# A change to a kernel

A Trainium2 kernel in raw Bass. Each change is traced through the code before it is run; then its result is given, and at the end why.

## The inputs

From the reference program:

~~~python
kernel_name = 'mk_flamingo_gated_d2_seqx_r8_1b9f37'
~~~

The reference program's inputs, by name, type and shape:

~~~text
x: float32 [16, 128, 256]
ctx_1024: float32 [16, 128, 128]
mask_BxS2_bf1: bool [16, 128]
g_xattn: float32 [2]
g_ffn: float32 [2]
L0_xattn_Wq: float32 [256, 2048]
L0_xattn_Wk: float32 [128, 2048]
L0_xattn_Wv: float32 [128, 2048]
L0_xattn_Wo: float32 [2048, 256]
L0_xattn_gq: float32 [128]
L0_xattn_gk: float32 [128]
L0_ffn_gate_W_packed: int32 [2048, 128]
L0_ffn_gate_scales: float32 [2048, 8]
L0_ffn_up_W_packed: int32 [2048, 128]
L0_ffn_up_scales: float32 [2048, 8]
L0_ffn_down_W_packed: int32 [256, 1024]
L0_ffn_down_scales: float32 [256, 64]
L1_xattn_Wq: float32 [256, 2048]
L1_xattn_Wk: float32 [128, 1024]
L1_xattn_Wv: float32 [128, 1024]
L1_xattn_Wo: float32 [2048, 256]
L1_ffn_W_router: float32 [8, 256]
L1_ffn_W_sgate: float32 [1, 256]
L1_ffn_Ws_gate_up: float32 [256, 1408]
L1_ffn_Ws_down: float32 [704, 256]
L1_ffn_We_gate_up: float32 [8, 256, 352]
L1_ffn_We_down: float32 [8, 176, 256]
~~~

## The kernel

This version passes the check below. Parts that the changes do not touch are left out, as marked.

~~~python
from contextlib import ExitStack
import concourse.bass as bass
from concourse import mybir
F32 = mybir.dt.float32
F32R = mybir.dt.float32r
I32 = mybir.dt.int32
U8 = mybir.dt.uint8
F8 = mybir.dt.float8e3
ALU = mybir.AluOpType
ACT = mybir.ActivationFunctionType
AX = mybir.AxisListType
P = 128
B = 16
D = 256
KD = D // P
H = 16
GB = 4
G = B // GB
N = GB * P
QH = 4
NQ = H // QH
EPS = 1e-5
MASKED = -float(2 ** 100)
SKV = 8
I_SH, I_MOE, E = 704, 176, 8
NF0 = 2048
def f32(ap):
    return ap.bitcast(F32)
class Core:
    def __init__(self, nc, ctx):
        self.nc, self.ctx = nc, ctx
        self.x = self.sb("x_sb", [P, B, D])
        self.ident = self.sb("ident", [P, P])
        self.gates = self.sb("gates", [P, 4])
        self.half = self.sb("half", [P, 16])
        self.bn, self.mv, self.rstd = self.sb("bn", [P, GB, 6]), self.sb("mv", [P, 7, GB]), self.sb("rstd", [P, GB])
        self.bank = [ctx.enter_context(nc.psum_tensor(f"bank{i}", [P, N], F32)) for i in range(8)]
        self.sems = []
        self.x_loaded = self.sem("x_loaded_first"), self.sem("x_loaded_rest")
    def sem(self, name):
        self.sems.append(self.nc.alloc_semaphore(name))
        return self.sems[-1]
    def recycle_semaphores(self, kept):
        self.nc.clear_and_free_semaphores([s for s in self.sems if s not in kept])
        self.sems = list(kept)
        self.nc.all_engine_barrier()
    def sb(self, name, shape, dt=F32):
        return self.ctx.enter_context(self.nc.sbuf_tensor(name, shape, dt))
    def two_views(self, name, shape, ctx):
        offset = (self.nc.sbuf_base + 31) // 32 * 32
        rounded = ctx.enter_context(self.nc.sbuf_tensor(f"{name}_lo", shape, F32R))
        return self.nc.alloc_sbuf_tensor_at(f"{name}_raw", shape, F32, offset=offset), rounded
def three_pass(nc, out, w, x, start, stop):
    nc.tensor.matmul(out, w[0], x[0], start=start, stop=False)
    nc.tensor.matmul(out, w[0], x[1], start=False, stop=False)
    return nc.tensor.matmul(out, w[1], x[0], start=False, stop=stop)
class TokenNorm:
    def __init__(self, nc, core, name, tiles=None):
        self.nc, self.core = nc, core
        self.bn, self.mv, self.rstd = tiles or (core.bn, core.mv, core.rstd)
        self.stats_ready, self.halves_ready, self.moments_ready, self.rstd_ready = self.sems = [
            core.sem(f"{n}_{name}") for n in ("stats_ready", "halves_ready", "moments_ready", "rstd_ready")]
# ... lines 63 to 77 left out
    def root(self, pool, m):
        pool.wait_ge(self.moments_ready, m + 1)
        self.nc.gpsimd.tensor_tensor(self.rstd[:, :], self.mv[:, 1, :], self.core.half[:, 0:GB], ALU.pow).then_inc(self.rstd_ready, 1)
    def normalise(self, dve, m, xn, ready):
        dve.wait_ge(self.rstd_ready, m + 1)
        for b in range(GB):
            last = self.nc.vector.tensor_scalar(xn[:, b, :], flat(self.core.x[:, bass.ds(m * GB + b, 1), :]), self.mv[:, 0, b:b + 1],
                                                self.rstd[:, b:b + 1], ALU.subtract, ALU.mult)
        last.then_inc(ready, 1)
def credit(name):
    return {"k_summed": 2, "pc_ready": 1, "out_read": 1}.get(name, 0)
def flat(ap):
    return ap.rearrange("p a b -> p (a b)")
class EarlyWeights:
    def __init__(self, nc, core, offset, a):
        def at(name, shape, first):
            return nc.alloc_sbuf_tensor_at(name, shape, F32, offset=offset + 4 * first)
        self.v, self.k, self.o = at("v_early", [P, SKV * P], 0), at("k_early", [P, SKV * P], SKV * P), at("o_early", [P, H, D], 2 * SKV * P)
        self.ctx = at("ctx_early", [P, B, P], 2 * SKV * P + H * D)
        self.loaded = {n: core.sem(f"{n}_early_loaded") for n in "vkoc"}
        self.a = a
    def load(self, sp):
        a = self.a
        sp.dma_start(self.v[:, :], a["L1_xattn_Wv"]).then_inc(self.loaded["v"], 16)
        sp.dma_start(self.k[:, :], a["L1_xattn_Wk"]).then_inc(self.loaded["k"], 16)
        sp.dma_start(self.ctx[:, :, :], a["ctx_1024"].rearrange("b s c -> s b c")).then_inc(self.loaded["c"], 16)
        sp.dma_start(self.o[:, :, :], a["L1_xattn_Wo"].rearrange("(h d) e -> d h e", d=P)).then_inc(self.loaded["o"], 16)
def prepare_attention(nc, core, layer, Wq, Wk, Wv, Wo, w, a, early, norm):
# ... lines 106 to 110 left out
    with ExitStack() as ctx:
        def sb(name, shape, dt=F32):
            return ctx.enter_context(nc.sbuf_tensor(f"{name}_p{layer}", shape, dt))
        def sem(name):
            return core.sem(f"{name}_p{layer}")
# ... lines 116 to 139 left out
        def is_product(n):
            return units[n][0] in ("vo", "m")
        def before(n):
            return sum(is_product(k) == is_product(n) for k in range(n))
        with nc.Block() as block:
# ... lines 145 to 167 left out
                def _(pool):
                    nc.gpsimd.memset(core.ident[:, :], 0.0).then_inc(zeroed, 1)
                    nc.gpsimd.memset(core.half[:, :], -0.5).then_inc(made, 1)
                    pool.wait_ge(zeroed, 1)
                    nc.gpsimd.affine_select(out=core.ident[:, :], in_=core.ident[:, :], compare_op=ALU.not_equal,
                                            fill=1.0, base=0, pattern=[[-1, P]], channel_multiplier=1).then_inc(ident_made, 1)
                    pool.wait_ge(made, 1)
                    pool.wait_ge(raw_hi, 2)
                    nc.gpsimd.tensor_tensor(w["q"][1][:, 1, :], q_raw[:, 1, :], f32(w["q"][0][:, 1, :]), ALU.subtract)
            else:
                @block.gpsimd
                def _(pool):
                    norm.root(pool, 0)
# ... lines 181 to 219 left out
            def target(kind, i, part):
                if kind == "vo":
                    return flat(w["vo"][part][:, 2 * i:2 * i + 2, :])
                return w["q"][part].rearrange("p k (h c) -> p h k c", c=P)[:, 2 * i:2 * i + 2, :, :]
            def bank_view(n, kind):
                return core.bank[n % 8][:, :].rearrange("p (h k c) -> p h k c", h=2, k=KD) if kind == "m" else core.bank[n % 8][:, :]
            @block.scalar
            def _(act):
# ... lines 228 to 230 left out
                for n, (kind, i) in enumerate(units):
                    if layer == 0 and units[n] in as_loaded:
                        k = as_loaded.index(units[n])
                        act.wait_ge(loaded_q[k], 16)
                        nc.scalar.activation(w["q"][0][:, k, :], q_raw[:, k, :], ACT.Copy).then_inc(raw_hi, 1)
# ... lines 236 to 250 left out
            def _(dve):
# ... lines 252 to 265 left out
                for n, (kind, i) in enumerate(units):
                    if not is_product(n):
                        continue
                    if layer == 0 and units[n] == as_loaded[0]:
                        dve.wait_ge(raw_hi, 1)
                        nc.vector.tensor_tensor(w["q"][1][:, 0, :], q_raw[:, 0, :], f32(w["q"][0][:, 0, :]), ALU.subtract)
# ... lines 272 to 274 left out
                if layer == 0:
                    dve.wait_ge(raw_hi, KD + 1)
                    nc.vector.tensor_tensor(w["k"][1][:, :], k_raw[:, :], f32(w["k"][0][:, :]), ALU.subtract)
def quad_order(layer, j):
    text = """
        K0 S1 Kc0 X0 EX0 Sm1 W0 R0 Kq0 K1 K2 W1 Rp0 K3 EX1 Kc1 Kq1 Kc2 Kr0 Kc3 X1 T0 R1 Th0 Kq2 S2 Kr1 Tl0 Kq3
        Q0 C0 Rp1 T1 Q1 Kr2 S3 Qv0 Kr3 Sm2 Ch0 KN0 QT0 Cl0 Th1 Qv1 KH0 Qq0 W2 EX2 Sm3 QTc0 Tl1 Q2 R2 Qr0 EX3 C1
        Rp2 Qq1 QT1 Qv2 Q3 Ch1 R3 Qr1 T2 QTc1 Cl1 Qv3 Qq2 Qr2 KT0 Th2 KH1 Tl2 CT0 KTc0 W3 KH2 KT1 Rp3 QT2 C2 Qq3
        KH3 LNA0 KTc1 E0 QTc2 Ch2 E1 T3 KT2 Th3 KTc2 KT3 KTc3 Qp0 Qp1 Qp2 Cl2 QT3 Tl3 QTc3 LNB0 C3 Qr3 Ch3
        CT1 Cl3 Qp3 CN0 S4 Sm4""" if layer == 0 else """
        X0 X1 NX0 NX1 EX0 S1 Sm1 Q0 R0 Rp0 Qc0 EX1 W0 LNA0 NA0 RQ0 Q1 R1 Rp1 W1 T0 S2 Th0 Tl0 RT0 RQ1 W2 C0 T1 W3 S3 Sm2 Qc1 EX2 R2 Rp2
        Th1 Tl1 Ch0 Cl0 RK0 RL0 C1 Sm3 E0 T2 E1 Ch1 Cl1 Th2 Tl2 PL0 EX3 Q2 Q3 R3 Rp3 SC0 SC1 Qc2 LNB0 NB0 RS0 Qc3 C2 Ch2 Cl2 T3 Th3 Tl3
        S4 Sm4 C3 SC2 SC3 Ch3 Cl3 CN0"""
    only = {"LNA": 2, "LNB": 2, "X": 3, "CT": 2, "CN": NQ - 1, "E": NQ, "NA": 1, "NB": 1, "NX": 2, "RT": 2, "RL": 2, "RS": 2,
            "RQ": 3, "RK": 3, "PL": 3, "SC": 3}
    order = []
    for word in text.split():
        name, i = word.rstrip("01234"), int(word[-1])
        if only.get(name, j) == j:
            order.append((name, i % GB, j + i // GB))
    return order
ROUTE = ("SR", "NA", "NB", "NX", "RT", "RL", "RS", "RQ", "RK", "PL", "SC")
NEXT = ("LNA", "LNB", "X", "CT", "CN")
PROJ = ("K", "Kc", "Kq", "Kr", "KN", "KH", "KT", "KTc", "Q", "Qc", "Qv", "Qq", "Qr", "Qp", "QT", "QTc")
RING = ("X", "CT", "K", "Q", "KT", "QT", "SR", "NX", "RT", "RK", "XF")
DRAINED = {"Kc": "K", "Qc": "Q", "Qv": "Q", "KTc": "KT", "QTc": "QT", "RL": "RT", "PL": "RK"}
def orders_of(layer):
    def each(j, *names):
        return [(name, i, j) for i in range(4) for name in names]
    pre = NQ - 1
    start = [("LNA", 0, pre)] if layer == 0 else []
    start += [("LNB", 0, pre)]
    if layer == 0:
        start += [("CT", 0, pre), ("CT", 1, pre)] + [("K", 0, pre), ("Kc", 0, pre), ("K", 1, pre), ("Kc", 1, pre), ("Kq", 0, pre), ("Kr", 0, pre), ("K", 2, pre), ("Kc", 2, pre),
                                                    ("Kq", 1, pre), ("Kr", 1, pre), ("K", 3, pre), ("Kc", 3, pre)] + [(n, i, pre) for i in (2, 3) for n in ("Kq", "Kr")]
    start += [("X", 0, pre), ("X", 1, pre)]
    if layer == 0:
        start += [("KN", 0, pre)] + each(pre, "KH") + [("Q", 0, pre), ("Qv", 0, pre)]
        for i in range(4):
            start += [("Q", i + 1, pre)] * (i < 3) + [("Qq", i, pre), ("QT", i, pre), ("QTc", i, pre), ("Qr", i, pre), ("Qp", i, pre)]
            start += [("Qv", i + 1, pre)] * (i < 3)
        start += each(pre, "KT", "KTc")
    else:
        start += each(pre, "Q", "Qc") + [("SR", 0, pre)]
    start += [("S", 0, NQ), ("Sm", 0, NQ), ("CN", 0, pre)]
    start += [s for s in quad_order(layer, NQ) if s[0] not in ("W", "E") and s[0] not in ROUTE]
    body = [s for j in range(1, NQ + 1) for s in quad_order(layer, j)]
    last = [s for j in range(1, NQ) for s in quad_order(layer, j)
            if s[0] not in NEXT and not (j == NQ - 1 and s[0] in PROJ) and s[2] < NQ]
    if layer == 1:
        for i, behind in ((0, ("Tl", 2, NQ - 1)), (1, ("Cl", 2, NQ - 1))):
            last.insert(last.index(behind) + 1, ("SH", i, NQ))
    if layer == 0:
        last += [("LNF", 0, NQ)] + each(NQ, "W")
    else:
        last += [("SH", 2, NQ), ("W", 0, NQ), ("XF", 0, NQ), ("SH", 3, NQ), ("W", 1, NQ), ("XF", 1, NQ), ("W", 2, NQ), ("SH", 4, NQ), ("W", 3, NQ), ("SH", 5, NQ)]
    last += [("E", 0, NQ), ("E", 1, NQ)]
    return {"start": start, "plain": [s for s in body if s[0] not in ROUTE], "body": body, "last": last}
def attention(nc, core, layer, w, a, gate_up, norm, norm_after, packed, router):
    L = layer
    ctx_dram = a["ctx_1024"]
    with ExitStack() as ctx:
        def sb(name, shape, dt=F32):
            return ctx.enter_context(nc.sbuf_tensor(f"{name}_a{L}", shape, dt))
        def pair(name, shape):
            return [sb(f"{name}_{p}", shape, F32R) for p in ("hi", "lo")]
        sems = {}
        def sem(name):
            if name not in sems:
                sems[name] = core.sem(f"{name}_a{L}")
            return sems[name]
        q = sb("q", [P, 2, QH, N])
        probs = sb("probs", [P, 2, QH, P])
        pt = pair("pt", [P, QH * P])
        pc = pair("pc", [P, 2, GB, QH, P])
        xt = w["xt"] if L == 1 else pair("xt", [P, KD, N])
        cn = pair("cn", [P, GB, P])
        ctx_raw = sb("ctx_raw", [P, GB, P])
# ... lines 353 to 372 left out
        root = float(P) ** -0.5
        def out_of(b):
            return out_bank[b // 2][:, b % 2 * D:(b % 2 + 1) * D]
        def quads(g, j):
            return g * NQ + j
        def nth(per, m, i):
            return m * per + (i + 1)
        def round_of(name, g, j):
            if name in PROJ:
                return quads(g, j + 1)
            if name in NEXT:
                return g + 1
            if name in ROUTE:
                return max(g - 1, 0)
            if name == "E":
                return g
            return quads(g, j)
        per = {"X": 2, "CT": 2, "K": 4, "Q": 4, "KT": 4, "QT": 4, "NX": 2, "SR": 1, "RT": 1, "RK": 1, "XF": 2}
        filled = {n: sem(f"{n.lower()}_filled") for n in per if n not in ROUTE and n != "XF"}
        released = {"X": sem("x_split"), "CT": sem("ct_split"), "K": sem("k_copied"), "KT": sem("kt_copied"),
                    "Q": sem("q_tok_copied" if L == 0 else "q_copied"), "QT": sem("q_copied")}
        orders = orders_of(L)
        rings = {}
        for part, order in orders.items():
# ... lines 397 to 416 left out
        with nc.Block() as block:
            @block.sync
            def _(sp):
                def load(g):
                    src = ctx_dram[bass.ds(g * GB, GB)].rearrange("b s c -> s b c")
                    sp.dma_start(ctx_raw[:, :, :], src).then_inc(sem("ctx_loaded"), 16)
# ... lines 423 to 425 left out
                with sp.Fori(1, G) as g:
                    sp.wait_ge(sem("cn_ready"), g)
                    load(g)
                sp.wait_ge(filled["Q"], 4 * G * NQ)
                if L == 0:
                    packed.load(sp)
# ... lines 432 to 434 left out
            def _(pe):
                def bank_free(part, g, step):
                    ring, slots = rings[part]
                    at = ring.index(step)
                    if at < 2 and part == "start":
                        return proj_bank[slots[step]]
                    before, gb = (ring, g) if at >= 2 else (rings["body"][0], g - 1)
                    n, i, j = before[at - 2]
                    pe.wait_ge(released[n], nth(per[n], round_of(n, gb, j), i))
                    return proj_bank[slots[step]]
                def step(part, g, name, i, j):
# ... lines 446 to 464 left out
                    elif name == "K":
                        if i % 2 == 0:
                            pe.wait_ge(sem("ct_split"), nth(2, g + (j + 1) // NQ, i // 2))
                        t = (j + 1) % NQ
                        cols = slice(t * QH * P, (t + 1) * QH * P)
                        last = three_pass(nc, bank[:, :], [c[:, i, :] for c in ct], [k[:, cols] for k in w["k"]], True, True)
                    elif name == "Q":
                        if i == 0:
                            pe.wait_ge(sem("x_split"), nth(2, g + (j + 1) // NQ, 1))
                        h = (j + 1) % NQ * QH + i
                        cols = slice((j + 1) % NQ * QH * P, ((j + 1) % NQ + 1) * QH * P)
                        for k in range(KD if L == 0 else 0):
                            last = three_pass(nc, bank[:, :], [a[:, k, i * P:(i + 1) * P] for a in xt], [a[:, k, cols] for a in w["q"]],
                                              k == 0, k == KD - 1)
                        for k in range(KD if L == 1 else 0):
                            last = three_pass(nc, bank[:, :], [a[:, k, h * P:(h + 1) * P] for a in w["q"]], [a[:, k, :] for a in xt],
                                              k == 0, k == KD - 1)
                    elif name == "KT":
# ... lines 483 to 489 left out
                    elif name == "S":
# ... lines 491 to 495 left out
                        if L == 1:
                            batch = (g + j // NQ) * GB + i
                            bias = w["bias"][:, bass.ds(batch * P, P)].unsqueeze(1).to_broadcast([P, QH, P])
                            nc.tensor.matmul(bank[:, :], w["bias_row"][:, :], bias, start=True, stop=False)
                            keys = w["ctx_t"][:, bass.ds(batch * P, P)]
                        for h in range(QH):
                            last = nc.tensor.matmul(bank[:, h * P:(h + 1) * P], q[:, j % 2, h, i * P:(i + 1) * P],
                                                    kt[:, i, h * P:(h + 1) * P] if L == 0 else keys, start=L == 0, stop=L == 0 or h == QH - 1)
                        last.then_inc(sem("s_filled"), 1)
                        return
# ... lines 506 to 509 left out
                        last.then_inc(sem("t_filled"), 1)
                        return
                    elif name == "C":
                        if i == 0 and j == NQ:
                            pe.wait_ge(sem("cn_ready"), g + 2)
                        pe.wait_ge(sem("pt_ready"), nth(4, m, i))
                        pe.wait_ge(sem("pc_ready"), m * 4 + i + credit("pc_ready"))
                        last = three_pass(nc, c_bank[:, :], [a[:, i, :] for a in cn], [a[:, :] for a in pt], True, True)
                        last.then_inc(sem("c_filled"), 1)
                        return
                    elif name == "W":
                        if i == 0:
                            pe.wait_ge(sem("pc_ready"), nth(4, m - 1, GB - 1) + credit("pc_ready"))
                        if i == 0 and j == 1:
                            pe.wait_ge(sem("out_read"), 2 * g + credit("out_read"))
                        hh = (j - 1) * QH + i
                        for b in range(GB):
                            last = three_pass(nc, out_of(b), [a[:, (j - 1) % 2, b, i, :] for a in pc], [a[:, hh, :] for a in w["vo"]],
                                              hh == 0 and b % 2 == 0, hh == H - 1 and b % 2 == 1)
                        last.then_inc(sem("w_done"), 1)
                        return
                    else:
                        return
                    last.then_inc(filled[name], 1)
                step.engine = pe
                walk(step)
            @block.scalar
            def _(act):
                def step(part, g, name, i, j):
                    m = round_of(name, g, j)
                    fill = DRAINED.get(name, name)
                    bank = proj_bank[rings[part][1][(fill, i, j)]] if (fill, i, j) in rings[part][1] else None
                    if name in ROUTE:
                        router.scalar_step(act, name, m, i, bank)
                    elif name == "XF":
                        gate_up.tokens_hi(act, 0, i, bank)
                    elif name == "SH":
                        act.wait_ge(sem("s_filled"), 4 * G * NQ)
                        gate_up.weights_hi(act, i)
                    if name in ("X", "CT", "KTc", "Qc", "QTc"):
                        act.wait_ge(filled[fill], nth(per[fill], m, i))
                    if name == "X":
                        nc.scalar.activation(xt[0][:, i, :], bank[:, :], ACT.Copy).then_inc(sem("x_hi_ready"), 1)
# ... lines 553 to 564 left out
                    elif name == "Kq":
                        act.wait_ge(sem("k_summed"), nth(4, m, i) - 2 + credit("k_summed"))
                        act.wait_ge(sem("k_copied"), nth(4, m, i))
                        nc.scalar.activation(k_sq[:, i % 2, :], k_raw[:, i, :], ACT.Square).then_inc(sem("k_squared"), 1)
# ... lines 569 to 578 left out
                    elif name == "Ch":
                        act.wait_ge(sem("c_filled"), nth(4, m, i))
                        nc.scalar.activation(flat(pc[0][:, j % 2, i, :, :]), c_bank[:, :], ACT.Copy).then_inc(sem("pc_hi_ready"), 1)
                    elif name == "CN":
                        if L == 0:
# ... lines 584 to 592 left out
            def _(dve):
                def step(part, g, name, i, j):
# ... lines 595 to 628 left out
                    elif name == "KN":
                        dve.wait_ge(sem("k_summed"), nth(4, m, GB - 1) + credit("k_summed"))
                        nc.vector.tensor_scalar(k_ss[:, :], k_ss[:, :], P * EPS, None, ALU.add).then_inc(sem("k_ss_ready"), 1)
                    elif name == "Qr":
# ... lines 633 to 637 left out
                    elif name == "Sm":
                        dve.wait_ge(sem("s_filled"), nth(4, m, i))
                        nc.vector.tensor_reduce(nmax[:, i % 2, :], s_bank[i % 2][:, :].rearrange("p (h s) -> p h s", s=P), AX.X, ALU.max,
                                                negate=True).then_inc(sem("max_ready"), 1)
                        if L == 0 and i == 0:
                            dve.wait_ge(sem("q_norm_ready"), nth(4, m, QH - 1))
                        dve.wait_ge(sem("max_ready"), nth(4, m, i))
# ... lines 645 to 648 left out
                        last.then_inc(sem("bias_ready"), 1)
                    elif name == "R":
                        dve.wait_ge(sem("exp_done"), nth(4, m, i))
                        nc.vector.reciprocal(rden[:, i % 2, :], den[:, i % 2, :]).then_inc(sem("rden_ready"), 1)
                    elif name == "Tl":
                        dve.wait_ge(sem("pt_hi_ready"), nth(4, m, i))
                        nc.vector.tensor_tensor(pt[1][:, :], t_bank[:, :], f32(pt[0][:, :]), ALU.subtract).then_inc(sem("pt_ready"), 1)
                    elif name == "Cl":
                        dve.wait_ge(sem("pc_hi_ready"), nth(4, m, i))
                        hi, lo = (flat(c[:, j % 2, i, :, :]) for c in pc)
                        nc.vector.tensor_tensor(lo, c_bank[:, :], f32(hi), ALU.subtract).then_inc(sem("pc_ready"), 1)
                    elif name == "CN":
                        if L == 1:
                            dve.wait_ge(sem("ctx_loaded"), m * 16 + 16)
                            mask = w["mask_col"][:, bass.ds(m * GB, GB)].unsqueeze(2).to_broadcast([P, GB, P])
                            nc.vector.tensor_tensor(cm[:, :, :], ctx_raw[:, :, :], mask, ALU.mult).then_inc(sem("ctx_masked"), 1)
                        dve.wait_ge(sem("cn_hi_ready"), m + 1)
                        src = ctx_raw if L == 0 else cm
                        nc.vector.tensor_tensor(flat(cn[1][:, :, :]), flat(src[:, :, :]), f32(flat(cn[0][:, :, :])),
                                                ALU.subtract).then_inc(sem("cn_ready"), 1)
                    elif name == "E":
                        dve.wait_ge(sem("w_done"), g * H + H)
                        here = flat(core.x[:, bass.ds(g * GB + 2 * i, 2), :])
                        nc.vector.scalar_tensor_tensor(out=here, in0=out_bank[i][:, :], scalar=core.gates[:, L:L + 1], in1=here,
                                                       op0=ALU.mult, op1=ALU.add).then_inc(sem("out_read"), 1)
                for first in ["pc_ready", "out_read"] + (["k_summed"] if L == 0 else []):
                    dve.sem_inc(sem(first), credit(first))
                step.engine = dve
                walk(step)
            @block.gpsimd
            def _(pool):
                def step(part, g, name, i, j):
                    m = round_of(name, g, j)
                    if name in ROUTE:
                        router.gpsimd_step(pool, name, m, i, None)
                    elif name == "LNF":
                        norm_after.root(pool, 0)
                    elif name == "LNA":
                        norm.root(pool, m)
                    elif name == "Rp":
                        pool.wait_ge(sem("rden_ready"), nth(4, m, i))
                        scale = rden[:, i % 2, :].unsqueeze(2).to_broadcast([P, QH, P])
                        nc.gpsimd.tensor_tensor(probs[:, i % 2, :, :], probs[:, i % 2, :, :], scale, ALU.mult).then_inc(sem("probs_scaled"), 1)
# ... lines 692 to 705 left out
def flamingo(nc, a, out):
    with ExitStack() as whole:
# ... lines 708 to 710 left out
        for layer in range(2):
# ... lines 712 to 715 left out
            else:
                whole.enter_context(nc.sbuf_tensor("router_space", [P, ROUTER_SPACE // 4], F32))
                router = Router(nc, core, a, shared_space)
            home = (nc.sbuf_base + 31) // 32 * 32
            with ExitStack() as ctx:
                def pair(name, shape):
                    return [ctx.enter_context(nc.sbuf_tensor(f"{name}_{p}{layer}", shape, F32R)) for p in ("hi", "lo")]
                def sb(name, shape, dt=F32):
                    return ctx.enter_context(nc.sbuf_tensor(f"{name}{layer}", shape, dt))
                if layer == 0:
                    w = {"q": pair("wq", [P, KD, H * P]), "vo": pair("wvo", [P, H, D])}
                    w["k"] = pair("wk", [P, H * P])
                    w["gain"] = sb("gain", [P, 1])
                else:
                    w = {"vo": pair("wvo", [P, H, D])}
                    gate_up = SharedFront(nc, core, router)
                    w["q"], w["xt"] = pair("wq", [P, KD, H * P]), pair("xt_a", [P, KD, N])
# ... lines 733 to 748 left out
class PackedWeights:
    BLOCK = 32
    CODE_BITS = 0xB8 - 256 << 24
    W = 3 * P
    def __init__(self, nc, core, a, offset):
        self.nc, self.a = nc, a
        def at(name, shape, dt=F32):
            tile = nc.alloc_sbuf_tensor_at(f"{name}_dq", shape, dt, offset=self.end)
            self.end += 4 * int(shape[1] if len(shape) == 2 else shape[1] * shape[2] * shape[3])
            return tile
        self.end = offset
        self.words = at("words", [P, NF0 // P, 3, P], I32)
        self.scale_raw = at("scale_raw", [P, 3 * P])
        self.scale = at("scale", [P, NF0 // P, 3, 8])
        self.loaded = core.sem("packed_loaded")
    def load(self, sp):
        a = self.a
        def rows(v):
            return v.rearrange("(t p) c -> p t c", p=P)
        for m, name in enumerate(("gate", "up")):
            sp.dma_start(self.words[:, :, m, :], rows(a[f"L0_ffn_{name}_W_packed"])).then_inc(self.loaded, 16)
            sp.dma_start(self.scale_raw[:, m * P:(m + 1) * P].rearrange("p (t c) -> p t c", c=8), rows(a[f"L0_ffn_{name}_scales"])).then_inc(self.loaded, 16)
        for e in range(KD):
            sp.dma_start(self.words[:, :, 2, e * (P // 2):(e + 1) * (P // 2)],
                         a["L0_ffn_down_W_packed"][e * P:(e + 1) * P].rearrange("p (t c) -> p t c", c=P // 2)).then_inc(self.loaded, 16)
        sp.dma_start(self.scale_raw[:, 2 * P:3 * P].rearrange("p (e c) -> p e c", e=KD),
                     a["L0_ffn_down_scales"].rearrange("(e p) c -> p e c", p=P)).then_inc(self.loaded, 16)
    LOADS = 7
# ... lines 777 to 780 left out
        def at(name, shape, *kinds):
            tiles = [nc.alloc_sbuf_tensor_at(f"{name}_{view}", shape, dt, offset=self.end) for view, dt in kinds]
            self.end += 4 * shape[1] * shape[2]
            return tiles
# ... lines 785 to 792 left out
    def load(self, dma, a):
        dma.dma_start(self.ws_raw[:, :, :], a["L1_ffn_Ws_gate_up"].rearrange("(k c) n -> c k n", c=P)).then_inc(self.loaded, 16)
        for k in range(KD):
            dma.dma_start(self.we_raw[:, k, :].rearrange("p (e n) -> p e n", e=E),
                          a["L1_ffn_We_gate_up"][:, k * P:(k + 1) * P, :].rearrange("e c n -> c e n")).then_inc(self.loaded, 16)
    def columns(self, i):
        return [slice(half * I_SH + i * P, half * I_SH + min((i + 1) * P, I_SH)) for half in range(2)]
    def xt_of(self, part, k, m):
        return self.xt[part][:, m, k * N:(k + 1) * N]
    def transpose_tokens(self, m, k, bank):
        for b in range(GB):
            last = self.nc.tensor.transpose(bank[:, b * P:(b + 1) * P], self.router.pay[:, m * GB + b, k * P:(k + 1) * P], self.core.ident[:, :])
        last.then_inc(self.filled, 1)
    def tokens_hi(self, act, m, k, bank):
        act.wait_ge(self.filled, 2 * m + k + 1)
        self.nc.scalar.activation(self.xt_of(0, k, m), bank[:, :], ACT.Copy).then_inc(self.x_hi_ready, 1)
    def tokens_lo(self, dve, m, k, bank):
        dve.wait_ge(self.x_hi_ready, 2 * m + k + 1)
        self.nc.vector.tensor_tensor(self.xt_of(1, k, m), bank[:, :], f32(self.xt_of(0, k, m)), ALU.subtract).then_inc(self.released, 1)
    def weights_hi(self, act, i):
        if i == 0:
            act.wait_ge(self.loaded, 16 * 3)
        for cols in self.columns(i):
            self.nc.scalar.activation(self.ws[0][:, :, cols], self.ws_raw[:, :, cols], ACT.Copy).then_inc(self.ws_hi, 1)
    def weights_lo(self, dve, i):
        for half, cols in enumerate(self.columns(i)):
            dve.wait_ge(self.ws_hi, 2 * i + half + 1)
            last = self.nc.vector.tensor_tensor(self.ws[1][:, :, cols], self.ws_raw[:, :, cols], f32(self.ws[0][:, :, cols]), ALU.subtract)
        last.then_inc(self.ws_split, 1)
def feed_forward(nc, core, early, norm, packed):
    NT = NF0 // P
    LAG = 2
    with ExitStack() as ctx:
        def sb(name, shape, dt=F32):
            return ctx.enter_context(nc.sbuf_tensor(f"{name}_f0", shape, dt))
        def pair(name, shape):
            return [sb(f"{name}_{p}", shape, F32R) for p in ("hi", "lo")]
        sems = {}
        def sem(name):
            if name not in sems:
                sems[name] = core.sem(f"{name}_f0")
            return sems[name]
# ... lines 835 to 839 left out
        def xt_of(part, k, m):
            return xt[part][:, bass.ds((m * KD + k) * N, N)]
# ... lines 842 to 848 left out
        out_bank, misc, g_bank, u_bank = core.bank[0:2], core.bank[2:4], core.bank[4:6], core.bank[6:8]
        def out_of(b):
            return out_bank[b // 2][:, b % 2 * D:(b % 2 + 1) * D]
        ahead = {3: ["LNA 0"], 5: ["LNB 0"], 7: ["X 0", "X 1"]}
        late = {10: ["LNA 0"], 12: ["LNB 0"], 14: ["X 0", "X 1"]}
        def steps(*words, groups=0):
            return [(word.split()[0], int(word.split()[1]), groups) for word in words]
        def dequantised(i):
            return steps(*([f"CO {i + 4}"] if i + 4 < NT else []), *([f"VA {i + 3}"] if i + 3 < NT else []),
                         *([f"DG {i + 2}", f"DD {i + 2}"] if i + 2 < NT else []))
        def group_order(finish, prepare):
            rest = ["FLUSH 0"] + [f"D {i}" for i in range(NT - LAG, NT)]
            order = []
            for i in range(NT):
                order += steps(f"GU {i}") + (steps(*rest, groups=-1) if finish and i == 0 else [])
                order += steps("E 1", groups=-1) if finish and i == 1 else []
                order += steps(f"A {i}")
                order += steps("E 0", groups=-1) if finish and i == 0 else []
                order += [] if finish else dequantised(i)
                order += steps(f"D {i - LAG}") if i >= LAG else []
                order += steps(*(ahead if finish else late).get(i, []), groups=1) if prepare else []
            return order + (steps(*rest, "E 0", "E 1") if not prepare else [])
# ... lines 871 to 876 left out
        for part, order in orders.items():
# ... lines 878 to 881 left out
        def nth(n, m, i):
            return m * n + (i + 1)
        def walk(emit):
            for s in orders["start"]:
                emit("start", 0, *s)
            with emit.engine.Fori(1, G - 1) as g:
                for s in orders["body"]:
                    emit("body", g, *s)
            for s in orders["last"]:
                emit("last", G - 1, *s)
        def wait_past(engine, semaphore, count):
            if not isinstance(count, int) or count > 0:
                engine.wait_ge(semaphore, count)
        with nc.Block() as block:
            @block.sync
            def _(sp):
                sp.wait_ge(sem("value_ready"), 2 * NT)
                early.load(sp)
            @block.tensor
            def _(pe):
                def bank_free(part, g, step):
                    ring, slots = rings[part]
                    k = ring.index(step)
                    if k >= 2 or part != "start":
                        before, gb = (ring, g) if k >= 2 else (rings["body"][0], g - 1)
                        n, i, groups = before[k - 2]
                        pe.wait_ge(released[n], nth(per[n], gb + groups, i))
                    return misc[slots[step]]
# ... lines 910 to 955 left out
                def split_hi(m, i):
                    act.wait_ge(sem("up_read"), m * NT + i + 1)
                    nc.scalar.activation(hs[0][:, i % (LAG + 1), :], hid[:, i % 2, :], ACT.Copy).then_inc(sem("h_hi_ready"), 1)
# ... lines 959 to 982 left out
                def split_lo(m, i):
                    dve.wait_ge(sem("h_hi_ready"), m * NT + i + 1)
                    s = i % (LAG + 1)
                    nc.vector.tensor_tensor(hs[1][:, s, :], hid[:, i % 2, :], f32(hs[0][:, s, :]), ALU.subtract).then_inc(sem("h_ready"), 1)
# ... lines 987 to 1058 left out
REGION = 17 * P
TILES = (2 * B * P + E * (P - 1)) // P
PAY = D + 2
SLOTS = 6
EI = I_MOE // 2
TOGETHER = 3
NF = E + 1
ROUTER_SPACE = 33792
class Router:
    def __init__(self, nc, core, a, offset):
        self.nc, self.core, self.a, self.end = nc, core, a, offset
        def at(name, shape, dt=F32):
            size = 4
            for n in shape[1:]:
                size *= n
            tile = nc.alloc_sbuf_tensor_at(f"{name}_r", shape, dt, offset=self.end)
            self.end += (size + 31) // 32 * 32
            return tile
        def sem(name):
            return core.sem(f"{name}_r")
        self.pay_space = offset
        self.pay = at("pay", [P, B, PAY])
        self.before, self.ones = at("before", [P, P], F32R), at("ones", [P, P], F32R)
# ... lines 1082 to 1099 left out
        self.rows_in = nc.dram_tensor("rows_in", (E * REGION, PAY), F32, kind="Internal").ap()
# ... lines 1101 to 1107 left out
    def load(self, sp):
        sp.dma_start(self.raw[0:1, :], self.a["L1_ffn_W_sgate"]).then_inc(self.loaded, 16)
        sp.dma_start(self.raw[1:NF, :], self.a["L1_ffn_W_router"]).then_inc(self.loaded, 16)
    def tensor_step(self, pe, name, m, i, bank):
# ... lines 1112 to 1121 left out
        elif name == "RT":
            if m == 0:
                pe.wait_ge(self.released["SR"], 1)
            pe.wait_ge(self.released["NX"], 2 * m + 2)
            for b in range(GB):
                for k in range(KD):
# ... lines 1128 to 1142 left out
    def scalar_step(self, act, name, m, i, bank):
# ... lines 1144 to 1147 left out
        elif name == "NX":
            act.wait_ge(self.filled["NX"], 2 * m + i + 1)
            if m and i == 0:
                act.wait_ge(self.filled["RT"], m)
            nc.scalar.activation(self.tokens[:, i, :], bank[:, :], ACT.Copy).then_inc(self.released["NX"], 1)
        elif name == "RL":
            act.wait_ge(self.shifted_ready, m + 1)
            nc.scalar.activation(flat(self.expd[:, :, :]), flat(self.shifted[:, :, :]), ACT.Exp).then_inc(self.exp_ready, 1)
    def chained(self, dve, ins):
        self.steps += 1
        ins.then_inc(self.router_step, 1)
        dve.wait_ge(self.router_step, self.steps)
    def vector_step(self, dve, name, m, i, bank):
# ... lines 1161 to 1168 left out
        elif name == "RL":
            dve.wait_ge(self.filled["RT"], m + 1)
            nc.vector.tensor_copy(logit[:, :, :], bank[:, 0:64].rearrange("p (b r) -> p b r", r=16)[:, :, 0:NF]).then_inc(self.released["RT"], 1)
            dve.wait_ge(self.released["RT"], m + 1)
            self.chained(dve, nc.vector.tensor_reduce(self.lmax[:, :], logit[:, :, 1:NF], AX.X, ALU.max))
            nc.vector.tensor_scalar(shifted[:, :, 0:1], logit[:, :, 0:1], -1.0, None, ALU.mult)
# ... lines 1175 to 1183 left out
        elif name == "RQ":
# ... lines 1185 to 1193 left out
            else:
                self.chained(dve, nc.vector.tensor_tensor(above[:, :, :, :], above[:, :, :, :], ties[:, :, :, :], ALU.add))
                self.chained(dve, nc.vector.tensor_reduce(rank[:, :, :], above[:, :, :, :], AX.X, ALU.add))
                if m:
                    dve.wait_ge(self.filled["RK"], m)
                nc.vector.tensor_scalar(self.member[:, :], flat(rank[:, :, :]), 2.0, None, ALU.is_lt).then_inc(self.member_ready, 1)
                nc.vector.tensor_scalar(chosen[:, 0, :, :], rank[:, :, :], 0.0, None, ALU.is_equal)
                self.chained(dve, nc.vector.tensor_scalar(chosen[:, 1, :, :], rank[:, :, :], 1.0, None, ALU.is_equal))
        elif name == "PL":
            if m == 0:
                dve.wait_ge(self.counted, 6)
            dve.wait_ge(self.filled["RK"], m + 1)
            placed = bank[:, 0:GB * E].rearrange("p (b e) -> p b e", e=E)
            nc.vector.tensor_tensor(facts[:, 0, :, :], placed, self.base[:, m:m + 1, :].to_broadcast([P, GB, E]), ALU.add)
            nc.vector.tensor_tensor(self.base[:, m + 1, :], self.base[:, m, :], bank[:, 64:64 + E], ALU.add).then_inc(self.released["RK"], 1)
            dve.wait_ge(self.released["RK"], m + 1)
            prod = self.prod
            self.chained(dve, nc.vector.tensor_tensor(prod[:, :, :, :], chosen[:, :, :, :].rearrange("p r b e -> p r (b e)").unsqueeze(2).to_broadcast([P, 2, 3, GB * E]),
# ... lines 1212 to 1217 left out
    def scatter(self, row, where, out, done):
        self.nc.gpsimd.indirect_dma_start(out, bass.IndirectOffsetOnAxis(where, 0), row, None).then_inc(done, 16)
    def gpsimd_step(self, pool, name, m, i, bank):
        nc, before, tri, base = self.nc, self.before, self.tri, self.base
# ... lines 1222 to 1235 left out
        elif name == "NA":
            self.norm.root(pool, m)
        elif name == "SC":
            b = m * GB + i
            pool.wait_ge(self.places_ready, m + 1)
            for r in range(2):
                self.scatter(self.pay[:, b, :], self.row_of[:, r, b:b + 1], self.rows_in[:, :], self.rows_sent)
def routed_feed_forward(nc, core, a, out_dram, gate_up, router, home):
    sems = {}
    def sem(name):
        if name not in sems:
            sems[name] = core.sem(f"{name}_f1")
        return sems[name]
    def at(name, offset, shape, dt=F32):
        return nc.alloc_sbuf_tensor_at(f"{name}_f1", shape, dt, offset=offset)
# ... lines 1251 to 1256 left out
    free = [gate_up.end]
    def behind(name, shape, dt=F32):
        size = 4
        for n in shape[1:]:
            size *= n
        free[0] += size
        return at(name, free[0] - size, shape, dt)
    we = [we_hi, we_lo]
    de_space = free[0]
    de_raw, de_lo = behind("de_raw", [P, 2, E, D]), at("de_lo", de_space, [P, 2, E, D], F32R)
    de = [behind("de_hi", [P, 2, E, D], F32R), de_lo]
    hs = [behind(f"hs_{n}", [P, 3, N], F32R) for n in ("hi", "lo")]
    act_space = free[0]
    act_g = behind("act_g", [P, 2, N])
    assert free[0] <= nc.sbuf_usable_end
    ds = [at("ds_hi", router.end, [P, SLOTS, D], F32R), ds_lo]
    expert_f, first, local, expert_i, row_i = [at(n, router.scratch + 160 * k, [P, 40], t) for k, (n, t) in enumerate(
        (("expert_f", F32), ("first", F32), ("local", F32), ("expert_i", I32), ("row_i", I32)))]
    past, pad_rows = at("past", router.scratch + 800, [P, 40, E]), at("pad_rows", router.scratch + 2080, [P, PAY])
    number, spill, goal, dest, base = router.number, router.spill, router.goal, router.dest, router.base
    lo_space = xt_space + 4 * G * KD * N
    xs_raw, y_sb = at("xs_raw", xt_space, [P, 3, PAY]), at("y_sb", xt_space + 4 * KD * N, [P, 3, D])
    e_act, e_hid = at("e_act", act_space, [P, 2, I_MOE]), at("e_hid", act_space + 2 * 4 * I_MOE, [P, 2, I_MOE])
    xs = [at(f"xs_{n}", lo_space + 2048 * k, [P, 2, KD * P], F32R) for k, n in enumerate(("hi", "lo"))]
    ht = [at(f"ht_{n}", lo_space + 4096 + 2048 * k, [P, 2, 2 * P], F32R) for k, n in enumerate(("hi", "lo"))]
    de_flat = [v[:, :, :, :].rearrange("p c e d -> p c (e d)") for v in de]
    y_tok = [at(f"y_tok{k}", space, [P, 2, GB, 2 * D]) for k, space in enumerate((router.pay_space, home))]
    y_tok = [y_tok[m // 2][:, m % 2, :, :] for m in range(G)]
    rows_out = nc.dram_tensor("rows_out", (2 * B * P + TILES * P, D), F32, kind="Internal").ap()
    by_token = rows_out[0:2 * B * P].rearrange("(b s r) d -> s b (r d)", s=P, r=2)
    out_bank, misc, g_bank, u_bank = core.bank[0:2], core.bank[2:4], core.bank[4:6], core.bank[6:8]
    AHEAD = 13
    LAST = G - 1
    def width(i):
        return min(P, I_SH - i * P)
    def out_of(b):
        return out_bank[b // 2][:, b % 2 * D:(b % 2 + 1) * D]
    extras = {
        0: ["NB 3", "SE 0", "SE 1"],
        1: ["NX 3 0", "NX 3 1", "SD 0", "SE 2", "SE 3"],
        2: ["RT 3", "SD 1", "SE 4", "SE 5"],
        3: ["RL 3", "SD 2", "SE 6", "SE 7"],
        4: ["RS 3", "RQ 3 0", "SD 3", "SD 4", "SX 0"],
        5: ["X 1 0", "X 1 1", "RQ 3 1", "SD 5", "SX 1", "SX 2"],
        6: ["RK 3", "SX 3", "SX 4"],
        7: ["PL 3", "SC 3 0", "SC 3 1", "SC 3 2", "SC 3 3"],
        8: ["TB 0", "SX 5"],
        9: ["X 2 0", "X 2 1", "SX 6"],
        10: ["X 3 0", "X 3 1", "SX 7"],
        16: ["CB 0 0"], 17: ["CB 0 1"], 18: ["CB 1 0"], 19: ["CB 1 1"], 20: ["CB 2 0"], 21: ["CB 2 1"], 22: ["CB 3 0"], 23: ["CB 3 1"],
    }
    def steps(*words):
        return [(w.split()[0], *(int(n) for n in w.split()[1:])) for w in words]
    def finish(m):
        return steps(f"FL {m}", f"D {m} 4", f"D {m} 5")
    def slot(s):
        m, i = divmod(s, SLOTS)
        out = steps(f"GU {s}")
        if i == 0 and s:
            out += finish(m - 1)
        if m and i == 1:
            out += steps(f"E {m - 1} 1")
        out += steps(f"A {s}")
        if i == 0 and s:
            out += steps(f"E {m - 1} 0")
        if i >= 2:
            out += steps(f"D {m} {i - 2}")
        return out + steps(*extras.get(s, []))
    order = steps("NA 3")
    for s in range(AHEAD):
# ... lines 1327 to 1337 left out
    filled = {"X": gate_up.filled, "XT": sem("xt_filled"), **router.filled}
    released = {"X": gate_up.released, "XT": sem("xt_released"), **router.released}
    ring = [s for s in order if s[0] in filled]
    def count(step):
        name, arg = step[0], step[1:]
        if name in ("X", "NX"):
            return 2 * arg[0] + arg[1] + 1
        return arg[0] + 1
    def bank_of(step):
        return misc[ring.index(step) % 2]
    def routing_bank(step):
        fill = {"RL": ("RT", *step[1:]), "PL": ("RK", *step[1:])}.get(step[0], step)
        return bank_of(fill) if fill in ring else None
    def routing(step):
        return step[0], step[1], step[2] if len(step) > 2 else 0, routing_bank(step)
    with nc.Block() as block:
# ... lines 1354 to 1391 left out
            def ring_bank(step):
                k = ring.index(step)
                if k >= 2:
                    old = ring[k - 2]
                    pe.wait_ge(released[old[0]], count(old))
                return misc[k % 2]
# ... lines 1398 to 1482 left out
            def split_hi(s):
                r = width(s % SLOTS)
                act.wait_ge(sem("up_freed"), s + 1)
                nc.scalar.activation(hs[0][0:r, s % 3, :], hid[0:r, s % 2, :], ACT.Copy).then_inc(sem("h_hi_ready"), 1)
# ... lines 1487 to 1543 left out
            def split_lo(s):
                r = width(s % SLOTS)
                dve.wait_ge(sem("h_hi_ready"), s + 1)
                nc.vector.tensor_tensor(hs[1][0:r, s % 3, :], hid[0:r, s % 2, :], f32(hs[0][0:r, s % 3, :]), ALU.subtract).then_inc(sem("h_ready"), 1)
            def chained(ins):
                router.chained(dve, ins)
# ... lines 1550 to 1644 left out
        def _(pool):
            for step in order:
# ... lines 1647 to 1658 left out
                elif name == "TB":
                    pool.wait_ge(router.filled["RT"], G)
                    nc.gpsimd.memset(pad_rows[:, :], 0.0).then_inc(sem("pads_made"), 1)
                    pool.wait_ge(sem("pads_made"), 1)
# ... lines 1663 to 1672 left out
_INS = ["x", "ctx_1024", "mask_BxS2_bf1", "g_xattn", "g_ffn",
# ... lines 1674 to 1677 left out
def kernel(**inputs):
# ... lines 1679 to 1683 left out
    for name in _INS:
# ... lines 1685 to 1688 left out
        aps[name] = nc.dram_tensor(f"in_{name}", v.shape, mybir.dt.from_np(v.dtype), kind="ExternalInput").ap()
    out = nc.dram_tensor("out", (B, P, D), F32, kind="ExternalOutput").ap()
# ... lines 1691 to 1694 left out
~~~

## The check

Each version is built for the chip and then run in the instruction-level simulator with its race detector on. The run must end, and the outputs must be finite and agree with the reference within bounds. A version can fail by a data race, a semaphore race, a deadlock, NaN or inf, wrong values, a read of memory that it has not written, or a refusal by the build. The simulator fills memory that was never written with NaN and refuses most reads of bytes that still belong to an earlier tile. The race detector takes semaphore waits and drains, with what follows from them, as order. Queue order serves between TensorE's matmuls and transposes, except in the row-tile case below; on another engine it does not order a compute instruction's write after an earlier compute instruction's read, whatever the distance. It also counts as data races, when nothing orders them, two engines on one PSUM bank and 32-partition quadrant, reads included; two matmuls from different row tiles of one tiling mode into one bank and quadrant; and two Pool instructions in which different Q7 cores both read or both write the same 16 partitions, the cores being counted from each operand's start partition. A wait on an engine's compute instruction covers its earlier compute instructions. Most reads of SBUF or PSUM bytes last written under another tensor's name are refused, padding included.

## Change 1, to the kernel above

~~~diff
--- before.py
+++ after.py
@@ -293,6 +293,12 @@
         if only.get(name, j) == j:
             order.append((name, i % GB, j + i // GB))
     return order
+def final_quad():
+    text = """
+        EX0 S1 Sm1 R0 Rp0 EX1 W0 RQ0 R1 Rp1 T0 S2 Th0 Tl0 RQ1 W1 C0 Sm2 T1 S3 Ch0 Cl0 EX2 R2 Rp2 Th1 Tl1 RK0 W2 C1 Sm3 T2
+        Ch1 Cl1 EX3 Th2 Tl2 R3 Rp3 PL0 SC0 SC1 W3 C2 T3 Ch2 Cl2 SH0 Th3 Tl3 WB0 SH1 C3 WB1 XF0 Ch3 Cl3 SH2 WB2 XF1 SC2 SC3
+        SH3 WB3 E0 SH4 SH5 E1"""
+    return [(word[:-1], int(word[-1]), NQ if word[:-1] in ("SH", "XF", "WB", "E") else NQ - 1) for word in text.split()]
 ROUTE = ("SR", "NA", "NB", "NX", "RT", "RL", "RS", "RQ", "RK", "PL", "SC")
 NEXT = ("LNA", "LNB", "X", "CT", "CN")
 PROJ = ("K", "Kc", "Kq", "Kr", "KN", "KH", "KT", "KTc", "Q", "Qc", "Qv", "Qq", "Qr", "Qp", "QT", "QTc")
@@ -319,16 +325,9 @@
     start += [("S", 0, NQ), ("Sm", 0, NQ), ("CN", 0, pre)]
     start += [s for s in quad_order(layer, NQ) if s[0] not in ("W", "E") and s[0] not in ROUTE]
     body = [s for j in range(1, NQ + 1) for s in quad_order(layer, j)]
-    last = [s for j in range(1, NQ) for s in quad_order(layer, j)
+    last = [s for j in range(1, NQ if layer == 0 else NQ - 1) for s in quad_order(layer, j)
             if s[0] not in NEXT and not (j == NQ - 1 and s[0] in PROJ) and s[2] < NQ]
-    if layer == 1:
-        for i, behind in ((0, ("Tl", 2, NQ - 1)), (1, ("Cl", 2, NQ - 1))):
-            last.insert(last.index(behind) + 1, ("SH", i, NQ))
-    if layer == 0:
-        last += [("LNF", 0, NQ)] + each(NQ, "W")
-    else:
-        last += [("SH", 2, NQ), ("W", 0, NQ), ("XF", 0, NQ), ("SH", 3, NQ), ("W", 1, NQ), ("XF", 1, NQ), ("W", 2, NQ), ("SH", 4, NQ), ("W", 3, NQ), ("SH", 5, NQ)]
-    last += [("E", 0, NQ), ("E", 1, NQ)]
+    last += [("LNF", 0, NQ)] + each(NQ, "W") + [("E", 0, NQ), ("E", 1, NQ)] if layer == 0 else final_quad()
     return {"start": start, "plain": [s for s in body if s[0] not in ROUTE], "body": body, "last": last}
 def attention(nc, core, layer, w, a, gate_up, norm, norm_after, packed, router):
     L = layer
@@ -528,6 +527,13 @@
                                               hh == 0 and b % 2 == 0, hh == H - 1 and b % 2 == 1)
                         last.then_inc(sem("w_done"), 1)
                         return
+                    elif name == "WB":
+                        pe.wait_ge(sem("pc_ready"), nth(4, m - 1, i) + credit("pc_ready"))
+                        for h in range(QH):
+                            last = three_pass(nc, out_of(i), [a[:, (j - 1) % 2, i, h, :] for a in pc], [a[:, H - QH + h, :] for a in w["vo"]],
+                                              False, h == QH - 1 and i % 2 == 1)
+                        last.then_inc(sem("w_done"), 1)
+                        return
                     else:
                         return
                     last.then_inc(filled[name], 1)
@@ -667,7 +673,7 @@
                         nc.vector.tensor_tensor(flat(cn[1][:, :, :]), flat(src[:, :, :]), f32(flat(cn[0][:, :, :])),
                                                 ALU.subtract).then_inc(sem("cn_ready"), 1)
                     elif name == "E":
-                        dve.wait_ge(sem("w_done"), g * H + H)
+                        dve.wait_ge(sem("w_done"), g * H + (H if L == 0 or part != "last" else H - QH + 2 * i + 2))
                         here = flat(core.x[:, bass.ds(g * GB + 2 * i, 2), :])
                         nc.vector.scalar_tensor_tensor(out=here, in0=out_bank[i][:, :], scalar=core.gates[:, L:L + 1], in1=here,
                                                        op0=ALU.mult, op1=ALU.add).then_inc(sem("out_read"), 1)
@@ -1292,17 +1298,19 @@
     def out_of(b):
         return out_bank[b // 2][:, b % 2 * D:(b % 2 + 1) * D]
     extras = {
-        0: ["NB 3", "SE 0", "SE 1"],
-        1: ["NX 3 0", "NX 3 1", "SD 0", "SE 2", "SE 3"],
-        2: ["RT 3", "SD 1", "SE 4", "SE 5"],
-        3: ["RL 3", "SD 2", "SE 6", "SE 7"],
-        4: ["RS 3", "RQ 3 0", "SD 3", "SD 4", "SX 0"],
-        5: ["X 1 0", "X 1 1", "RQ 3 1", "SD 5", "SX 1", "SX 2"],
-        6: ["RK 3", "SX 3", "SX 4"],
-        7: ["PL 3", "SC 3 0", "SC 3 1", "SC 3 2", "SC 3 3"],
-        8: ["TB 0", "SX 5"],
-        9: ["X 2 0", "X 2 1", "SX 6"],
-        10: ["X 3 0", "X 3 1", "SX 7"],
+        0: ["NB 3", "SD 0", "SD 1", "SE 0", "SE 1"],
+        1: ["NX 3 0", "NX 3 1", "SD 2", "SD 3", "SD 4", "SD 5", "SE 2"],
+        2: ["RT 3", "X 1 0", "X 1 1", "SE 3"],
+        3: ["RL 3"],
+        4: ["RS 3", "RQ 3 0", "SE 4", "SE 5"],
+        5: ["RQ 3 1", "SE 6", "SE 7"],
+        6: ["RK 3", "SX 0", "SX 1"],
+        7: ["PL 3", "SC 3 0", "SC 3 1", "SC 3 2", "SC 3 3", "SX 2"],
+        8: ["TB 0", "SX 3"],
+        9: ["X 2 0", "X 2 1", "SX 4"],
+        10: ["X 3 0", "X 3 1", "SX 5"],
+        11: ["SX 6"],
+        12: ["SX 7"],
         16: ["CB 0 0"], 17: ["CB 0 1"], 18: ["CB 1 0"], 19: ["CB 1 1"], 20: ["CB 2 0"], 21: ["CB 2 1"], 22: ["CB 3 0"], 23: ["CB 3 1"],
     }
     def steps(*words):
~~~

### Trace

1. The hunks in order.
- `final_quad()` is new: a word list giving (name, i, j), with j = 4 for SH, XF, WB, E and j = 3 otherwise.
- `orders_of`: layer 1's `last` takes quads 1 and 2 from `quad_order`, then `final_quad()`. Layer 0's tail is rewritten with the same content.
- PE gets `WB`: reads `pc`, `w["vo"]`, writes `out_of(i)`, waits on `pc_ready`, increments `w_done`.
- DVE `E`: the `w_done` threshold changes for layer 1 in `last`.
- `extras` of the routed feed-forward: SD, SE, SX and `X 1 0`, `X 1 1` move; slots 11 and 12 gain entries. This touches `misc` banks and `filled`/`released`.

2. Does `final_quad` keep every step? Listed: EX0-3, S1-3, Sm1-3, R0-3, Rp0-3, T0-3, Th0-3, Tl0-3, C0-3, Ch0-3, Cl0-3, W0-3, RQ0-1, RK0, PL0, SC0-3, SH0-5, XF0-1, WB0-3, E0-1. S0 and Sm0 of j = 3 come from `S4 Sm4` of quad 2, kept since `s[2] < NQ`. Layer 0's filter `range(1, NQ ...)` is unchanged. Complete.

3. `WB`, g = 3, j = 4: `round_of` gives 16, so the wait is `nth(4, 15, i) + 1` = 62 + i. The initial credit is 1, and Cl for (m = 15, i) is increment 61 + i, so the semaphore reads 62 + i just after it. The operand slot is (4 - 1) % 2 = 1, which is the slot `Cl` wrote at j = 3 (3 % 2 = 1). Heads are 12..15, as the old W at j = 4 used. The output has `start=False`, accumulating on W's heads 0..11; stop falls on the last head of the odd batch, as before. Matmul operands are still F32R in SBUF and the output is PSUM.

4. `E`: thresholds are 3*16 + 16 - 4 + 2i + 2 = 62 for E0 and 64 for E1. Before `WB`, `w_done` is 48 + 12 = 60; WB1 makes it 62 and WB3 makes it 64. E0 reads `out_bank[0]` while WB2 and WB3 may write `out_bank[1]`, another bank. The collision rule of the Trainium skill's PSUM page concerns one bank and quadrant, so these accesses are clear of each other.

5. Reuse of single buffers in `final_quad`. PE order is S1 W0 T0 S2 W1 C0 T1 S3 RK0 W2 C1 T2 W3 C2 T3 WB0 C3 WB1 XF0 WB2 XF1 WB3. `pt` is overwritten by Th(i+1); T(i+1) follows C(i) on PE in each case, and the skill's TensorE page says matmuls complete in program order. `c_bank` is guarded by C's wait on `pc_ready`. `rden` slot 0 is rewritten by R2 after Tl0, which follows T0 and so Rp0; R3 likewise comes after Tl1. `den` slot 0 is rewritten by EX2 behind Sm2, behind R0.

6. Can `final_quad` lock up? DVE tail: Cl1 Tl2 R3 PL0 Cl2 SH0 Tl3 SH1 XF0 Cl3 SH2 XF1 SH3 E0 SH4 SH5 E1. ACT tail: Ch1 EX3 Th2 Ch2 SH0 Th3 SH1 XF0 Ch3 SH2 XF1 SH3 SH4 SH5. XF0 on ACT waits for PE's XF0, behind C3 (Cl2, Tl3) and WB1 (Cl1); all of those precede XF0 on DVE. WB3 needs Cl3, which needs Ch3, after XF0 on ACT. There is no cycle in the printed waits.

7. The attention ring ends Q2 Q3 RK0 XF0 XF1 in both versions. XF1 takes RK0's bank and waits `released["RK"]`, incremented by PL0, which DVE runs before XF0. Closed by that order.

8. Now `extras`. Ring members are steps with names in `filled`: X, XT and the router's. Across slots 0 to 6 the ring reads NX 3 0, NX 3 1, RT 3, X 1 0, X 1 1, RK 3, both before and after the change. Thus banks alternate as before. What changes is the place of the drains: `RL 3` stays in slot 3, while X 1 moves from slot 5 to slot 2, ahead of it.

9. Who frees the bank X 1 1 needs? `ring_bank` does `old = ring[k - 2]` and `pe.wait_ge(released[old[0]], count(old))`. For X 1 0, old = NX 3 1: released by ACT in slot 1, fine. For X 1 1, old = RT 3, `count` = 4, so PE waits `released["RT"] >= 4`.

10. Who raises `released["RT"]` to 4? The `RL` branch of `vector_step`: `nc.vector.tensor_copy(logit[:, :, :], bank[:, 0:64]...).then_inc(self.released["RT"], 1)`, once per m. Attention runs m = 0, 1, 2 (`max(g - 1, 0)`, with g = 1 to 3), giving 3. The fourth is `RL 3` on DVE, in slot 3.

11. Does DVE get to `RL 3` without X 1 1? DVE's share of X is `tokens_lo`: `dve.wait_ge(self.x_hi_ready, 2 * m + k + 1)`, for (1, 1) a wait for 4. Value 4 comes from ACT's `tokens_hi(1, 1)`, which first does `act.wait_ge(self.filled, 4)`. `filled` reaches 4 only through PE's `transpose_tokens(1, 1)`, which stands behind PE's wait of step 9. X 0 0 and X 0 1 were the two XF steps, giving 2; X 1 0 gives 3.

12. The chain: PE at X 1 1 waits for DVE's RL 3; DVE at X 1 1, one slot before RL 3 in its in-order queue, waits for ACT; ACT waits for PE. In the old text RL 3 (slot 3) preceded X 1 1 (slot 5) on DVE, so the cycle did not exist. The dispatch loops of DVE and ACT in this block are left out, and so is the loop that concatenates `slot(s)`; but the printed pool loop is `for step in order`, `bank_of` and `ring` read the same single list, and `tokens_lo` is the printed method that raises `gate_up.released`.

13. Could a ring step between RT 3 and X 1 1 shift the pairing? In `slot(2)` the printed steps are GU 2, A 2, D 0 0 and then the extras; none of those three is among the printed keys X and XT, and RT 3, X 1 0, X 1 1 are adjacent words of one list. The distance of two therefore holds.

14. Remaining moves: SD 0 to 5 come earlier, in slots 0 and 1, ahead of D 0 0 in slot 2. SE 3 to 7 and SX move later, ending at slot 12, still within the first 13 slots. Their bodies are left out, so nothing further is claimed of them.

15. Weighing: the attention rework closes on its counts. The feed-forward move makes a three-engine circular wait at X 1 1, certain on every schedule because each wait has only one possible source. The forecast is a deadlock in the routed feed-forward.

Verdict before the run: it deadlocks (chance of passing: 4 in 100).

### Result

The version deadlocked.

~~~text
DeadlockException: Deadlock detected!
simulate(): machine quiescent with 33 timeline(s) still parked — deadlock:
  core 0 I-11347: parked on SemWait { wait: SyncWait { sync_type: semaphore, id: 181, ant_name: Some("table_ready_f1"), wait_mode: sem_ge_imm, wait_value: Some(1), wait_reg: None }, receive_overhead_ns: 0 }
  core 0 I-11807: parked on SemWait { wait: SyncWait { sync_type: semaphore, id: 120, ant_name: Some("rt_released_r"), wait_mode: sem_ge_imm, wait_value: Some(4), wait_reg: None }, receive_overhead_ns: 29 }
  core 0 I-14723: parked on SemWait { wait: SyncWait { sync_type: semaphore, id: 134, ant_name: Some("x_filled_f1"), wait_mode: sem_ge_imm, wait_value: Some(4), wait_reg: None }, receive_overhead_ns: 8 }
[cut]
~~~

## Trying a fix

Steps 9 to 12 found this. `rt_released_r` at 4 is the PE wait for `X 1 1`; `x_filled_f1` at 4 is ACT's in `tokens_hi(1, 1)`. The list is cut, and `table_ready_f1` is likely downstream. Both X 1 words must follow `RL 3`.

~~~diff
--- before.py
+++ after.py
@@ -1301,6 +1301,6 @@
         0: ["NB 3", "SD 0", "SD 1", "SE 0", "SE 1"],
         1: ["NX 3 0", "NX 3 1", "SD 2", "SD 3", "SD 4", "SD 5", "SE 2"],
-        2: ["RT 3", "X 1 0", "X 1 1", "SE 3"],
-        3: ["RL 3"],
+        2: ["RT 3", "SE 3"],
+        3: ["RL 3", "X 1 0", "X 1 1"],
         4: ["RS 3", "RQ 3 0", "SE 4", "SE 5"],
         5: ["RQ 3 1", "SE 6", "SE 7"],
~~~

DVE now reaches `RL 3` before either X 1 step, so `released["RT"]` gets its fourth count without them. The ring order is unchanged, X 1 still precedes slot 6, and `X 2 1` finds `PL 3` two slots earlier. The risk is in left-out code: the moved SD, SE and SX bodies may share space or counts that assumed their old places, and the deadlock may have hidden that. The printed waits favour a pass. Chance of passing: 80 in 100.

The patched version passed the check.

The pass confirms that the cycle at `X 1 1` is gone and that no second fault shows in the simulator; the patched version was not run on a chip. The patch cures the fault, giving up one slot of the three by which the change advanced X 1. "Both X 1 words must follow `RL 3`" is false: `X 1 0` waits on NX 3 1, so in this ring order only `X 1 1` had to follow `RL 3`. Naming `table_ready_f1` downstream guessed at left-out lines.

## Why change 1 failed

The deciding rule comes from the code, `old = ring[k - 2]` in `ring_bank`: a ring member's drain two back must not stand, on its in-order engine, behind work that needs the new member. In the first kernel RL 3 (slot 3) preceded X 1 1 (slot 5), and that order let PE's wait be met; the wait itself is what protects the bank. A chip would hang too: the same semaphores gate in-order queues.

The trace in hindsight. The forecast was right, and steps 9 to 12 decided it.

Recounted, these hold: the `WB` wait of 62 + i, the `w_done` values 60, 62 and 64, and the ring order of step 8.

Step 12 rested on left-out VectorE and ScalarE dispatch loops, and said so. The printed part of the message shows the PE and ACT waits of the cycle but not DVE's; the patch, which on these steps only moves both X 1 words behind `RL 3`, bears that link out. Steps 5 and 6 lean on left-out T, EX and VectorE XF lines.

The patched version keeps the `final_quad`, `WB` and `E` edits and the other `extras` moves, so its pass settles the doubts of steps 2 to 7 and 14 for the simulator, for all of them together and not hunk by hunk.

To carry over. When steps are moved in a list that several in-order engines walk and that also assigns two alternating banks, find for each ring member the one two back, and check that its drain stands earlier on the draining engine than any step that needs the new member, directly or through another engine.
